# A change to a kernel

A Trainium2 kernel in raw Bass. Each change is traced through the code before it is run; then its result is given, and at the end why.

## The inputs

The reference program's inputs, by name, type and shape:

~~~text
x: float32 [128, 32, 128]
ctx_1024: float32 [128, 257, 128]
fside_BxS2_0: float32 [128, 257]
itok_BxS2_0_99: int32 [128, 257]
mask_1x1xSxS2_fk1: float32 [1, 1, 32, 257]
L0_xattn_Wq: float32 [128, 128]
L0_xattn_bq: float32 [128]
L0_xattn_Wk: float32 [128, 128]
L0_xattn_bk: float32 [128]
L0_xattn_Wv: float32 [128, 128]
L0_xattn_bv: float32 [128]
L0_xattn_Wo: float32 [128, 128]
L0_xattn_bo: float32 [128]
L0_attn_time_decay: float32 [128]
L0_attn_time_first: float32 [128]
L0_attn_key_w: float32 [128, 128]
L0_attn_value_w: float32 [128, 128]
L0_attn_recep_w: float32 [128, 128]
L0_attn_out_w: float32 [128, 128]
L0_ffn_gate_w: float32 [128, 24]
L0_ffn_gate_b: float32 [24]
L0_ffn_w1: float32 [24, 128, 512]
L0_ffn_b1: float32 [24, 512]
L0_ffn_w2: float32 [24, 512, 128]
L0_ffn_b2: float32 [24, 128]
L1_xattn_wq_w: float32 [128, 128]
L1_xattn_wq_b: float32 [128]
L1_xattn_wk_w: float32 [128, 128]
L1_xattn_wk_b: float32 [128]
L1_xattn_wv_w: float32 [128, 128]
L1_xattn_wv_b: float32 [128]
L1_xattn_dense_w: float32 [128, 128]
L1_xattn_dense_b: float32 [128]
L1_attn_Wq: float32 [128, 512]
L1_attn_Wkv: float32 [128, 1024]
L1_attn_Wo: float32 [512, 128]
L1_attn_bo: float32 [128]
L1_attn_rel_emb: float32 [32, 8]
L1_ffn_W_exp: float32 [128, 512]
L1_ffn_b_exp: float32 [512]
L1_ffn_up_weights: float32 [9, 256, 2, 2]
L1_ffn_up_bias: float32 [512]
L1_ffn_down_weights: float32 [9, 256, 2, 2]
L1_ffn_W_con: float32 [512, 128]
L1_ffn_b_con: float32 [128]
L1_ffn_down_bias: float32 [128]
L2_xattn_wq: float32 [128, 128]
L2_xattn_bq: float32 [128]
L2_xattn_wk: float32 [128, 128]
L2_xattn_bk: float32 [128]
L2_xattn_wv: float32 [128, 128]
L2_xattn_bv: float32 [128]
L2_xattn_wo: float32 [128, 128]
L2_xattn_bo: float32 [128]
L2_attn_segment_pos: int32 [8, 512]
L2_attn_a_param: float32 [128]
L2_attn_ig_w: float32 [8, 16, 16]
L2_attn_ig_b: float32 [8, 16]
L2_attn_ag_w: float32 [8, 16, 16]
L2_attn_ag_b: float32 [8, 16]
L2_ffn_Wr: float32 [128, 8]
L2_ffn_W1: float32 [8, 128, 512]
L2_ffn_b1: float32 [8, 512]
L2_ffn_W2: float32 [8, 512, 128]
L2_ffn_b2: float32 [8, 128]
L2_ffn_fw1: float32 [128, 512]
L2_ffn_fb1: float32 [512]
L2_ffn_fw2: float32 [512, 128]
L2_ffn_fb2: float32 [128]
L3_xattn_Wq: float32 [128, 128]
L3_xattn_Wk: float32 [128, 128]
L3_xattn_Wv: float32 [128, 128]
L3_xattn_Wo: float32 [128, 128]
L3_xattn_bo: float32 [128]
L3_attn_in_proj_w: float32 [384, 128]
L3_attn_in_proj_b: float32 [384]
L3_attn_out_proj_w: float32 [128, 128]
L3_attn_out_proj_b: float32 [128]
L3_ffn_gate_w: float32 [8, 128]
L3_ffn_expert_w1: float32 [8, 128, 256]
L3_ffn_expert_w2: float32 [8, 256, 128]
L3_ffn_ln_gamma: float32 [128]
L3_ffn_ln_beta: float32 [128]
~~~

## The kernel

This version passes the check below. Parts that the changes do not touch are left out, as marked.

~~~python
from contextlib import ExitStack
import concourse.bass as bass
from concourse import mybir
F32 = mybir.dt.float32
I32 = mybir.dt.int32
ACT = mybir.ActivationFunctionType
ALU = mybir.AluOpType
AX = mybir.AxisListType
P = 128
NB = 128
S = 32
KEYS = 257
TILES = NB * S // P
BPT = P // S
GT = 4
GW = GT * P
GROUPS = TILES // GT
# ... lines 18 to 22 left out
SLOTS = ["x0_q", "x0_k", "x0_v", "x0_o", "a0_v", "a0_r", "a0_o", "x1_q", "x1_k", "x1_v", "x1_o",
# ... lines 24 to 26 left out
VECS = ["x0_bq", "x0_bk", "x0_bv", "x1_bq", "x1_bk", "x1_bv", "x2_bq", "x2_bk", "x2_bv",
# ... lines 28 to 30 left out
ROWS = ["x0_bo", "x1_bo", "a1_bo", "x2_bo", "x3_bo", "a3_bo", "b_con", "down_bias", "gamma", "beta", "zero"]
# ... lines 32 to 40 left out
DMA_SIGNALS = ["loaded", "ctx_loaded", "row_loaded", "w_loaded", "w_loaded0", "w_loaded1", "ct_loaded0", "ct_loaded1", "ct_loaded2",
               "ct_loaded3", "stored", "stored0", "stored1", "stored2", "stored3"] + \
              ["rows_kept", "w2_loaded"]
POOL_DMA_SIGNALS = [f"gathered{j}" for j in range(4)] + [f"scattered{j}" for j in range(4)]
SIGNALS = ["dve_passed", "pe_passed", "act_passed", "dve_step", "act_step", "pool_step",
# ... lines 46 to 55 left out
        self.sem, self.base, self.unit = sem, base, unit
    def __call__(self, k):
        return self.sem, self.base + k * self.unit
class Signals:
    CREDIT = 16
    def __init__(self, ctx, nc):
        self.sems = {n: ctx.enter_context(nc.semaphore(n)) for n in SIGNALS + DMA_SIGNALS + POOL_DMA_SIGNALS}
# ... lines 63 to 69 left out
class Steps:
# ... lines 71 to 73 left out
    def link(self, ins):
        self.k += 1
        ins.then_inc(self.signals.sems[self.name], 1)
        self.eng.wait_ge(self.signals.sems[self.name], self.base + self.k)
    def count(self, ins):
        self.k += 1
        ins.then_inc(self.signals.sems[self.name], 1)
    def wait(self):
        self.eng.wait_ge(self.signals.sems[self.name], self.base + self.k)
    def loop(self, start, stop, per):
        return _StepLoop(self, start, stop, per)
    def close(self):
        self.signals.total[self.name] = self.base + self.k
# ... lines 87 to 100 left out
def program(nc, T, out):
    with ExitStack() as ctx:
        def sb(name, shape, dt=F32):
            return ctx.enter_context(nc.sbuf_tensor(name, shape, dt))
        sig = Signals(ctx, nc)
        B = [ctx.enter_context(nc.psum_tensor(f"bank{i}", [P, 512], F32)) for i in range(8)]
        X = sb("X", [P, TILES, P])
        XNT = sb("XNT", [P, TILES * P])
        W = sb("W", [P, len(SLOTS), P])
        V = sb("V", [P, len(VECS)])
        R = sb("R", [1, len(ROWS), P])
# ... lines 112 to 117 stand in the diff
        def hold(scope, name, shape):
            names[name] = names.get(name, 0) + 1
            return scope.enter_context(nc.sbuf_tensor(f"{name}_{names[name]}", shape, F32))
        def const(name):
            return C[:, CAT[name][0]:CAT[name][1]]
        def w(name):
            return W[:, WAT[name], :]
        def v(name):
            return V[:, VAT[name]:VAT[name] + 1]
        def r(name):
            return R[0:1, RAT[name], :]
        ident = const("ident")
# ... lines 130 to 142 stand in the diff
                    if sig.credit[n] and n != "loaded":
# ... lines 144 to 153 stand in the diff
                xn = hold(c2, "xn", [P, TILES, P]) if XN is None else XN
                var_ready, rstd_ready, stat_ready = (sig(n, 2) for n in ("var_ready", "rstd_ready", "stat_ready"))
                xa_ready, xd_ready = sig("xn_ready", NA), sig("xd_ready", GROUPS - NA)
                xnT_psum, xnT_ready = sig("xnT_psum", GROUPS), sig("xnT_ready", GROUPS)
                psum = [sig(f"proj_psum{j}", GROUPS) for j in range(len(jobs))]
                done = [sig(f"proj_done{j}", GROUPS) for j in range(len(jobs))]
                kept = sig("rows_kept", GROUPS if XN is not None else 0)
                block = c2.enter_context(nc.Block())
                def wait_normed(eng, g):
                    eng.wait_ge(*(xa_ready(g + 1) if g < NA else xd_ready(g - NA + 1)))
                @block.sync
                def _(sp):
                    if XN is not None:
                        rows = T["token_rows"].rearrange("(t p) d -> p t d", p=P)
                        for g in range(GROUPS):
                            wait_normed(sp, g)
                            sp.dma_start(rows[:, g * GT:(g + 1) * GT, :], XN[:, g * GT:(g + 1) * GT, :]).then_inc(kept.sem, 16)
                    if fetch:
                        fetch(sp)
                @block.gpsimd
                def _(pool):
                    for h in range(2):
                        hs = slice(h * HT, (h + 1) * HT)
                        pool.wait_ge(*var_ready(h + 1))
                        pool.tensor_tensor(rstd[:, hs], var[:, hs], nhalf[:], ALU.pow).then_inc(rstd_ready.sem, 1)
                @block.vector
                def _(dve):
                    st_ = Steps(dve, sig, "dve_step")
                    st_.count(dve.memset(nhalf[:], -0.5))
                    for h in range(2):
# ... lines 184 to 186 left out
                        st_.wait()
# ... lines 188 to 195 left out
                    for h in range(2):
                        hs = slice(h * HT, (h + 1) * HT)
# ... lines 198 to 201 left out
                    for k in range(GROUPS):
                        if NA + k < GROUPS:
                            for j in range(GT):
                                t = (NA + k) * GT + j
                                ins = dve.tensor_scalar(xn[:, t, :], X[:, t, :], mean[:, t:t + 1], rstd[:, t:t + 1],
                                                        ALU.subtract, ALU.mult)
                                if j < GT - 1:
# ... lines 209 to 215 stand in the diff
                                                  ALU.add, ALU.mult).then_inc(done[j].sem, 1)
                    if add_back:
                        for g in range(GROUPS):
                            wait_normed(dve, g)
                            xg = X[:, g * GT:(g + 1) * GT, :]
                            st_.count(dve.tensor_tensor(xg, xg, xn[:, g * GT:(g + 1) * GT, :], ALU.add))
                    st_.close()
                @block.scalar
                def _(act):
                    for k in range(GROUPS + 3):
                        if k < NA:
                            act.wait_ge(*stat_ready(1 if k < GROUPS // 2 else 2))
                            for t in range(k * GT, (k + 1) * GT):
                                ins = act.activation(xn[:, t, :], X[:, t, :], ACT.Identity, bias=nmr[:, t:t + 1], scale=rstd[:, t:t + 1])
                            ins.then_inc(xa_ready.sem, 1)
                        g = k - 1
                        if 0 <= g < GROUPS:
# ... lines 233 to 243 stand in the diff
                        if k < GROUPS:
                            wait_normed(pe, k)
                            pe.wait_ge(*xnT_ready(k - 1))
                            for j in range(GT):
                                ins = pe.transpose(B[k % 2][:, j * P:(j + 1) * P], xn[:, k * GT + j, :], ident)
                            ins.then_inc(xnT_psum.sem, 1)
                        g = k - 1
                        if g >= 0 and jobs:
                            pe.wait_ge(*xnT_ready(g + 1))
                            for j, (to, wt, frm, bias, scale) in enumerate(jobs):
                                pe.wait_ge(*done[j](g - 1))
                                pe.matmul(B[2 + 2 * j + g % 2][:], wt, frm[:, g * GW:(g + 1) * GW],
                                          start=True, stop=True).then_inc(psum[j].sem, 1)
        def project(jobs):
            psum = [sig(f"proj_psum{j}", 8) for j in range(len(jobs))]
            done = [sig(f"proj_done{j}", 8) for j in range(len(jobs))]
            with nc.Block() as block:
                @block.tensor
                def _(pe):
                    with pe.Fori(0, GROUPS // 2) as i:
                        for q in range(2):
                            g = i * 2 + q
                            for j, (dst, wt, src, bias, scale) in enumerate(jobs):
                                pe.wait_ge(*done[j](g - 1))
                                pe.matmul(B[2 * j + q][:], wt, src[:, bass.ds(g * GW, GW)],
                                          start=True, stop=True).then_inc(psum[j].sem, 1)
                @block.vector
                def _(dve):
                    with dve.Fori(0, GROUPS // 2) as i:
                        for q in range(2):
                            g = i * 2 + q
                            for j in (0, 2):
                                if j < len(jobs):
                                    dst, wt, src, bias, scale = jobs[j]
# ... lines 278 to 280 left out
                if len(jobs) > 1:
                    assert jobs[1][4] == 1.0
                    @block.scalar
                    def _(act):
                        with act.Fori(0, GROUPS // 2) as i:
                            for q in range(2):
                                g = i * 2 + q
                                act.wait_ge(*psum[1](g + 1))
                                act.activation(jobs[1][0][:, bass.ds(g * GW, GW)], B[2 + q][:], ACT.Identity,
                                               bias=jobs[1][3]).then_inc(done[1].sem, 1)
        def attn16(name, src, bv, bo, causal):
            with ExitStack() as c2:
                def sb2(n, shape):
                    return hold(c2, n, shape)
                QT, KT, VT = sb2("QT", [P, TILES * P]), sb2("KT", [P, TILES * P]), sb2("VT", [P, TILES * P])
                jobs = [(QT, w(name + "_q"), XNT, v(name + "_bq"), 8 ** -0.5),
# ... lines 297 to 309 left out
                q_built, v_turned, v_built = sig("q_built", 32), sig("v_turned", 32), sig("v_built", 32)
                scores, centred, exp_ready = sig("scores", 32), sig("centred", 32), sig("exp_ready", 32)
                pT_ready, av_psum = sig("pT_ready", 32), sig("av_psum", 32)
                heads_ready, y_psum, x_added = sig("heads_ready", 32), sig("y_psum", 32), sig("x_added", 32)
                copied, b_done, e_normed = sig("copied", 1), sig("b_done", 1), sig("e_done", 32)
                SB = [B[0], B[1], B[6], B[7]]
                bvh = sb2("bvh", [P, 4])
                N = TILES
# ... lines 318 to 325 left out
                def _(pool):
                    def stages(t, q, ok):
                        pool.wait_ge(*scores(t - 1))
                        tok = bass.ds(t * P, P)
# ... lines 330 to 374 left out
                def _(act):
                    def stages(t, q, ok):
# ... lines 377 to 380 left out
                        if ok(u):
# ... lines 382 to 385 left out
                            for j in range(4):
                                ins = act.activation(m[:, z, j, :], B[2 + z][:, j * P:(j + 1) * P], ACT.Identity,
                                                     bias=bvh[:, j:j + 1], scale=const("head")[:, j:j + 1])
# ... lines 389 to 391 left out
                def _(dve):
                    st_ = Steps(dve, sig, "dve_step")
# ... lines 394 to 398 left out
                    dve.tensor_scalar(bvh[:], const("head"), v(bv), None, ALU.mult).then_inc(b_done.sem, 1)
                    def turn(t, q):
                        dve.wait_ge(*v_built(t - 1))
                        dve.transpose(vt[:, q, :], VT[:, bass.ds(t * P, P)]).then_inc(v_turned.sem, 1)
                    def stages(t, q, ok):
                        if ok(t):
# ... lines 405 to 409 left out
                            dve.tensor_tensor(sv, sv, mx[:, q, :].unsqueeze(2).to_broadcast([P, 16, S]),
                                              ALU.subtract).then_inc(centred.sem, 1)
                        u, z = t - 3, 1 - q
                        if ok(u):
                            dve.wait_ge(*y_psum(u + 1))
                            xt_ = X[:, bass.ds(u, 1), :]
                            dve.tensor_tensor(xt_, xt_, B[4 + z][:, 0:P].unsqueeze(1), ALU.add).then_inc(x_added.sem, 1)
                        if ok(t + 1):
                            turn(t + 1, 1 - q)
                        if ok(t):
                            dve.wait_ge(*exp_ready(t + 1))
                            sv = SB[t % 4][:].rearrange("p (g k) -> p g k", k=S)
                            st_.link(dve.tensor_reduce(sm[:, q, :], sv, AX.X, ALU.add))
                            st_.link(dve.reciprocal(sm[:, q, :], sm[:, q, :]))
                            dve.tensor_tensor(e[:, q, :].rearrange("p (g k) -> p g k", k=S), sv,
                                              sm[:, q, :].unsqueeze(2).to_broadcast([P, 16, S]), ALU.mult).then_inc(e_normed.sem, 1)
                            dve.wait_ge(*e_normed(t + 1))
                            dve.wait_ge(*av_psum(t - 1))
                            dve.transpose(pt[:, q, :], e[:, q, :]).then_inc(pT_ready.sem, 1)
                    run(dve, stages, 3)
                    st_.close()
        def rwkv():
            with ExitStack() as c2:
# ... lines 433 to 618 stand in the diff
                bias = hold(c2, "bias", [P, E])
                block = c2.enter_context(nc.Block())
                HT_ = TILES // 2
                @block.tensor
                def _(pe):
                    if bias_row is not None:
                        pe.matmul(B[2][:, 0:E], ones_row, bias_row, start=True, stop=True)
                    for h in range(2):
                        for j in range(HT_):
                            t = h * HT_ + j
                            ins = pe.matmul(B[h][:, j * E:(j + 1) * E], XNT[:, t * P:(t + 1) * P], gw, start=True, stop=True)
                        ins.then_inc(logits.sem, 1)
                @block.vector
                def _(dve):
                    st_ = Steps(dve, sig, "dve_step")
# ... lines 634 to 643 left out
                    st_.wait()
# ... lines 645 to 654 left out
        def route(kind, E, gw, bias_row, chosen):
            with ExitStack() as c2:
                def sb2(n, shape):
                    return hold(c2, n, shape)
# ... lines 659 to 664 left out
                a_done, b_done = sig("a_done", 1), sig("b_done", 1)
                c_done, d_done = (sig(n, E if kind == "capacity" else 0) for n in ("c_done", "d_done"))
                block = c2.enter_context(nc.Block())
                @block.scalar
                def _(act):
                    act.wait_ge(*a_done(1))
                    if kind == "pairs":
                        act.activation(m2[:], m2[:], ACT.Exp).then_inc(b_done.sem, 1)
                    else:
                        act.activation(G[:], G[:], ACT.Exp).then_inc(b_done.sem, 1)
                if kind == "capacity":
                    @block.tensor
                    def _(pe):
                        for e in range(E):
                            pe.wait_ge(*c_done(e + 1))
                            pe.matmul(B[0][:, 0:TILES], const("upto"), elig[:], start=True, stop=True)
                            pe.matmul(B[1][:, 0:TILES], const("ones"), elig[:], start=True, stop=True)\
                                .then_inc(d_done.sem, 1)
                @block.vector
                def _(dve):
                    st_ = Steps(dve, sig, "dve_step")
# ... lines 686 to 749 left out
                def sb2(n, shape):
                    return hold(c2, n, shape)
# ... lines 752 to 776 left out
                def _(sp):
                    def body(e, h, s, last):
                        sp.wait_ge(*down_psum(8 * (e - 1)))
                        sp.dma_start(W1[:, s, :], w1[bass.ds(e, 1)].rearrange("e p f -> p (e f)")).then_inc(w_loaded[s].sem, 16)
                        sp.dma_start(B1[:, s, :], b1[bass.ds(e, 1)].rearrange("e p c -> p (e c)")).then_inc(w_loaded[s].sem, 16)
                        sp.dma_start(W2[:, s], w2[bass.ds(e, 1)].rearrange("e (c p) n -> p (e c) n", p=P)).then_inc(w_loaded[s].sem, 16)
                    if ready is None:
                        over_experts(sp, body)
# ... lines 785 to 854 left out
                def sb2(n, shape):
                    return hold(c2, n, shape)
# ... lines 857 to 869 left out
                    def _(pe):
                        pe.wait_ge(*row_loaded(2))
                        for k in range(S):
                            ins = pe.matmul(B[0][:, 8 * k:8 * k + 8], hot[:, k * P:(k + 1) * P], emb[:], start=True, stop=True)
                        ins.then_inc(a_done.sem, 1)
# ... lines 875 to 980 left out
                    st_ = Steps(dve, sig, "dve_step")
# ... lines 982 to 1022 left out
                def sb2(n, shape):
                    return hold(c2, n, shape)
# ... lines 1025 to 1053 left out
                    st_ = Steps(dve, sig, "dve_step")
# ... lines 1055 to 1125 left out
                def sb2(n, shape):
                    return hold(c2, n, shape)
# ... lines 1128 to 1226 left out
                                act.sem_inc(sig.sems["act_passed"], 1)
# ... lines 1228 to 1261 left out
                def _(sp):
                    for gr in range(GROUPS):
                        if gr >= RING:
                            sp.wait_ge(*x_added(gr - RING + 1))
                        for k in range(K):
                            sp.dma_start(yg[:, gr % RING, k], outs[:, k, gr * GT:(gr + 1) * GT, :]).then_inc(back[gr % RING].sem, 16)
                @block.vector
                def _(dve):
                    st_ = Steps(dve, sig, "dve_step")
# ... lines 1271 to 1287 left out
        def moe(kind, E, K, FC, blocks, gw, bias_row, w1, b1, w2, b2, add_back, Y=None):
            with ExitStack() as c0:
                def sb2(n, shape):
                    return hold(c0, n, shape)
# ... lines 1292 to 1331 left out
                def _(act):
                    act.wait_ge(*a_done(1))
                    act.activation(fs[:], fs[:], ACT.Ln).then_inc(ln_done.sem, 1)
                @block.vector
                def _(dve):
                    st_ = Steps(dve, sig, "dve_step")
# ... lines 1338 to 1349 left out
                def sb2(n, shape):
                    return hold(c2, n, shape)
# ... lines 1352 to 1538 left out
                    st_ = Steps(dve, sig, "dve_step")
# ... lines 1540 to 1612 left out
        def butterfly_ffn():
            H2 = 512
            with ExitStack() as c2:
                def sb2(n, shape):
                    return hold(c2, n, shape)
                W1, W2, B1 = sb2("W1", [P, 1, H2]), sb2("W2", [P, 1, 4, P]), sb2("B1", [P, 1, 4])
                with ExitStack() as c3:
# ... lines 1620 to 1638 left out
                    b_done, c_done, d_done = (sig(n, 1) for n in ("b_done", "c_done", "d_done"))
                    block = c3.enter_context(nc.Block())
                    @block.sync
                    def _(sp):
                        sp.wait_ge(*b_done(1))
                        for k in range(4):
                            sp.dma_start(ubt[k * S:(k + 1) * S, :], ub[:, 0, 4 * k:4 * k + 4]).then_inc(spread.sem, 16)
# ... lines 1646 to 1654 left out
                        st_ = Steps(dve, sig, "dve_step")
# ... lines 1656 to 1692 left out
                    def _(pe):
                        pe.matmul(B[2][:, 0:P], ones_row, r("b_con"), start=True, stop=False)
                        pe.matmul(B[2][:, 0:P], ones_row, r("down_bias"), start=False, stop=True)
                        pe.wait_ge(*c_done(1))
                        for c in range(4):
                            ins = pe.transpose(B[0][:, c * P:(c + 1) * P], D[:, c * P:(c + 1) * P], ident)
                        ins.then_inc(d_done.sem, 1)
                experts(1, 4, X, None, None, None, None, ready=(W1, W2, B1))
        def norm_affine_add(Y):
            with ExitStack() as c2:
                def sb2(n, shape):
                    return hold(c2, n, shape)
# ... lines 1705 to 1707 left out
                var_ready, rstd_ready, a_done = sig("var_ready", 1), sig("rstd_ready", 1), sig("a_done", 1)
                x_added, stored = sig("x_added", 8), sig("stored", 8)
                block = c2.enter_context(nc.Block())
                @block.tensor
                def _(pe):
                    pe.matmul(B[0][:, 0:P], ones_row, r("gamma"), start=True, stop=True)
                    pe.matmul(B[0][:, P:2 * P], ones_row, r("beta"), start=True, stop=True).then_inc(a_done.sem, 1)
                @block.scalar
                def _(act):
                    st_ = Steps(act, sig, "act_step")
                    act.wait_ge(*var_ready(1))
                    st_.link(act.activation(var[:], var[:], ACT.Ln))
                    act.activation(rstd[:], var[:], ACT.Exp, scale=-0.5).then_inc(rstd_ready.sem, 1)
                    st_.close()
                @block.vector
                def _(dve):
                    st_ = Steps(dve, sig, "dve_step")
# ... lines 1725 to 1739 left out
                    with st_.loop(0, GROUPS // 2, 12) as i:
                        for q in range(2):
# ... lines 1742 to 1746 left out
                            st_.wait()
                            st_.link(dve.tensor_tensor(yn[:, q], yn[:, q], gb[:, 0, :].unsqueeze(1).to_broadcast([P, GT, P]), ALU.mult))
                            st_.link(dve.tensor_tensor(yn[:, q], yn[:, q], gb[:, 1, :].unsqueeze(1).to_broadcast([P, GT, P]), ALU.add))
                            xg = X[:, bass.ds(g * GT, GT), :]
                            dve.tensor_tensor(xg, xg, yn[:, q], ALU.add).then_inc(x_added.sem, 1)
                    st_.close()
                @block.sync
                def _(sp):
                    with sp.Fori(0, GROUPS) as g:
                        sp.wait_ge(*x_added(g + 1))
                        sp.dma_start(ot[:, bass.ds(g * GT, GT), :], X[:, bass.ds(g * GT, GT), :]).then_inc(stored.sem, 16)
                    sp.wait_ge(*stored(8))
        with ExitStack() as c0:
            ctx0 = hold(c0, "ctx0", [P, TILES * P])
            ctx_loaded = sig("ctx_loaded", 1)
            norm(fetch=lambda sp: sp.dma_start(ctx0[:], T["ctx_causal"]).then_inc(ctx_loaded.sem, 16))
            with nc.Block() as block:
# ... lines 1764 to 1770 stand in the diff
        key_rows()
        xattn("x1")
        attn8()
        butterfly_ffn()
        xattn("x2")
        rglru()
        moe("capacity", 9, 2, 4, 2 * TILES + 9 - 1, GW2[:], None, T["L2_w1"], T["L2_b1"], T["L2_w2"], T["L2_b2"], False)
        xattn("x3")
        attn16("a3", XNT, "a3_bv", "a3_bo", False)
        with ExitStack() as c0:
            Y = hold(c0, "Y", [P, TILES, P])
            moe("first", 8, 1, 2, TILES + 8 - 1, GW3[:], None, T["L3_w1"], T["L3_b1"], T["L3_w2"], None, False, Y)
# ... lines 1783 to 1877 left out
def kernel(**inputs):
# ... lines 1879 to 1883 left out
    T = {}
    feed = {}
    for name, a in arrays.items():
        a = np.ascontiguousarray(a)
        feed[f"in_{name}"] = a
        T[name] = nc.dram_tensor(f"in_{name}", a.shape, mybir.dt.from_np(a.dtype), kind="ExternalInput").ap()
    for name in ("rows_x2", "rows_x3", "rows_keep"):
        T[name] = nc.dram_tensor(name, (NB, KEYS), F32).ap()
    T["token_rows"] = nc.dram_tensor("token_rows", (TILES * P, P), F32).ap()
# ... lines 1893 to 1897 left out
~~~

## The check

Each version is built for the chip and then run in the instruction-level simulator with its race detector on. The run must end, and the outputs must be finite and agree with the reference within bounds. A version can fail by a data race, a semaphore race, a deadlock, NaN or inf, wrong values, a read of memory that it has not written, or a refusal by the build. The simulator fills memory that was never written with NaN and refuses most reads of bytes that still belong to an earlier tile.

## Change 1, to the kernel above

~~~diff
--- before.py
+++ after.py
@@ -112,6 +112,9 @@
         C = sb("C", [P, NCONST])
         GW0, GW2, GW3 = sb("GW0", [P, 24]), sb("GW2", [P, 8]), sb("GW3", [P, 8])
         GB = sb("GB", [1, 24])
+        RW, decay = sb("RW", [P, 2, S]), sb("decay", [P, 16, S])
+        recur = sb("recur", [P, S])
+        lru = sb("lru", [P, 4])
         mean = sb("mean", [P, TILES])
         rstd = sb("rstd", [P, TILES])
         names = {}
@@ -130,13 +133,18 @@
         ones_row = C[0:1, CAT["ones"][0]:CAT["ones"][0] + P]
         xt = T["x"].rearrange("(t b) s d -> (b s) t d", b=BPT)
         ot = out.rearrange("(t b) s d -> (b s) t d", b=BPT)
-        loaded, rest_loaded = sig("loaded", 2), sig("w_loaded1", 7)
-        with nc.Block() as block:
+        loaded, rest_loaded, vecs_loaded = sig("loaded", 2), sig("w_loaded1", 6), sig("w_loaded0", 1)
+        with ExitStack() as c1, nc.Block() as block:
+            pp, relu_td, low, bb, den = (hold(c1, n, [P, wd]) for n, wd in (("pp", S + 1), ("relu_td", S), ("low", S), ("bb", S + 1), ("den", S)))
+            ex = hold(c1, "ex", [P, 4, S])
+            c_done, d_done, a_done, b_done = (sig(n, 1) for n in ("c_done", "d_done", "a_done", "b_done"))
+            td, tf = v("time_decay"), v("time_first")
             @block.sync
             def _(sp):
+                sp.dma_start(V[:], T["vecs"]).then_inc(vecs_loaded.sem, 16)
                 for dst, src in ((X, xt), (C, T["consts"])):
                     sp.dma_start(dst[:], src).then_inc(loaded.sem, 16)
-                for dst, src in ((W, T["weights"]), (V, T["vecs"]), (R, T["rows"]), (GW0, T["gate0"]), (GB, T["gate0_b"]),
+                for dst, src in ((W, T["weights"]), (R, T["rows"]), (GW0, T["gate0"]), (GB, T["gate0_b"]),
                                  (GW2, T["gate2"]), (GW3, T["gate3"])):
                     sp.dma_start(dst[:], src).then_inc(rest_loaded.sem, 16)
                 for n, s in sig.sems.items():
@@ -144,10 +152,57 @@
                         sp.sem_inc(s, sig.credit[n])
                 sp.sem_inc(sig.sems["loaded"], sig.credit["loaded"])
                 sp.wait_ge(*loaded(2))
-        def norm(add_back=False, XN=None, fetch=None, jobs=()):
+            @block.scalar
+            def _(act):
+                st_ = Steps(act, sig, "act_step")
+                act.wait_ge(*vecs_loaded(1))
+                st_.link(act.activation(lru[:, 0:1], v("a_param"), ACT.Abs))
+                st_.link(act.activation(lru[:, 0:1], lru[:, 0:1], ACT.Exp, scale=-1.0))
+                act.activation(lru[:, 0:1], lru[:, 0:1], ACT.Ln, bias=1.0).then_inc(c_done.sem, 1)
+                act.wait_ge(*a_done(1))
+                act.activation(ex[:], ex[:], ACT.Exp).then_inc(b_done.sem, 1)
+                st_.close()
+            @block.vector
+            def _(dve):
+                st_ = Steps(dve, sig, "dve_step")
+                p0 = pp[:, 0:S]
+                st_.count(dve.memset(pp[:, 0:1], -10000.0))
+                st_.count(dve.memset(low[:], -3.0e38))
+                st_.count(dve.memset(bb[:, 0:1], 0.0))
+                st_.count(dve.memset(decay[:], 0.0))
+                st_.count(dve.memset(lru[:, 3:4], 0.0))
+                st_.count(dve.memset(relu_td[:], 0.0))
+                st_.wait()
+                dve.wait_ge(*vecs_loaded(1))
+                st_.link(dve.tensor_scalar(relu_td[:], relu_td[:], td, None, ALU.max))
+                st_.link(dve.tensor_tensor_scan(pp[:, 1:S + 1], relu_td[:], low[:], pp[:, 0:1], ALU.add, ALU.max))
+                for k, x in ((0, tf), (2, td)):
+                    st_.link(dve.tensor_scalar(ex[:, k + 1, :], p0, x, None, ALU.add))
+                    st_.link(dve.tensor_tensor(den[:], p0, ex[:, k + 1, :], ALU.max))
+                    st_.count(dve.tensor_tensor(ex[:, k, :], p0, den[:], ALU.subtract))
+                    ins = dve.tensor_tensor(ex[:, k + 1, :], ex[:, k + 1, :], den[:], ALU.subtract)
+                    st_.link(ins) if k == 0 else ins.then_inc(a_done.sem, 1)
+                dve.wait_ge(*b_done(1))
+                st_.link(dve.tensor_tensor_scan(bb[:, 1:S + 1], ex[:, 2, :], ex[:, 3, :], bb[:, 0:1], ALU.mult, ALU.add))
+                st_.link(dve.tensor_tensor(den[:], ex[:, 0, :], bb[:, 0:S], ALU.mult))
+                st_.link(dve.tensor_tensor(den[:], den[:], ex[:, 1, :], ALU.add))
+                st_.link(dve.tensor_scalar(den[:], den[:], 1e-6, None, ALU.add))
+                st_.link(dve.reciprocal(den[:], den[:]))
+                st_.count(dve.tensor_tensor(RW[:, 0, :], ex[:, 0, :], den[:], ALU.mult))
+                st_.count(dve.tensor_tensor(RW[:, 1, :], ex[:, 1, :], den[:], ALU.mult))
+                st_.count(dve.tensor_copy(recur[:], ex[:, 3, :]))
+                st_.link(dve.tensor_copy(decay[:, :, 1:S], ex[:, 2, 0:S - 1].unsqueeze(1).to_broadcast([P, 16, S - 1])))
+                dve.wait_ge(*c_done(1))
+                st_.link(dve.tensor_scalar(lru[:, 3:4], lru[:, 3:4], v("a_param"), None, ALU.max))
+                st_.link(dve.tensor_tensor(lru[:, 3:4], lru[:, 3:4], lru[:, 0:1], ALU.add))
+                st_.count(dve.tensor_scalar(lru[:, 0:1], lru[:, 3:4], -8.0, None, ALU.mult))
+                st_.count(dve.tensor_scalar(lru[:, 1:2], lru[:, 3:4], -16.0, None, ALU.mult))
+                st_.link(dve.tensor_scalar(lru[:, 2:3], lru[:, 3:4], 8.0, None, ALU.mult))
+                st_.close()
+        def norm(add_back=False, XN=None, fetch=None, jobs=(), gates=()):
             with ExitStack() as c2:
                 HT = TILES // 2
-                NA = (5, 6, 5, 6)[len(jobs)]
+                NA = (5, 6, 5, 6)[len(jobs)] if len(gates) < 2 else 2
                 st = hold(c2, "stats", [P, TILES, 6])
                 var, dif, nmr = (hold(c2, n, [P, TILES]) for n in ("var", "dif", "nmr"))
                 nhalf = hold(c2, "nhalf", [P, HT])
@@ -209,7 +264,7 @@
                                     st_.count(ins)
                             ins.then_inc(xd_ready.sem, 1)
                         for j in (0, 2):
-                            if j < len(jobs):
+                            if j < len(jobs) and j not in gates:
                                 to, wt, frm, bias, scale = jobs[j]
                                 dve.wait_ge(*psum[j](k + 1))
                                 dve.tensor_scalar(to[:, k * GW:(k + 1) * GW], B[2 + 2 * j + k % 2][:], bias, scale,
@@ -233,11 +288,13 @@
                             act.wait_ge(*xnT_psum(g + 1))
                             act.copy(XNT[:, g * GW:(g + 1) * GW], B[g % 2][:]).then_inc(xnT_ready.sem, 1)
                         g = k - 3
-                        if len(jobs) > 1 and 0 <= g < GROUPS:
-                            to, wt, frm, bias, scale = jobs[1]
-                            assert scale == 1.0
-                            act.wait_ge(*psum[1](g + 1))
-                            act.activation(to[:, g * GW:(g + 1) * GW], B[4 + g % 2][:], ACT.Identity, bias=bias).then_inc(done[1].sem, 1)
+                        for j in (0, 1):
+                            if (j == 1 or j in gates) and j < len(jobs) and 0 <= g < GROUPS:
+                                to, wt, frm, bias, scale = jobs[j]
+                                assert scale == 1.0
+                                act.wait_ge(*psum[j](g + 1))
+                                act.activation(to[:, g * GW:(g + 1) * GW], B[2 + 2 * j + g % 2][:],
+                                               ACT.Sigmoid if j in gates else ACT.Identity, bias=bias).then_inc(done[j].sem, 1)
                 @block.tensor
                 def _(pe):
                     for k in range(GROUPS + 1):
@@ -433,186 +490,122 @@
                 def sb2(n, shape):
                     return hold(c2, n, shape)
                 VT, RT = sb2("VT", [P, TILES * P]), sb2("RT", [P, TILES * P])
-                norm(jobs=[(VT, w("a0_v"), XNT, v("zero"), 1.0), (RT, w("a0_r"), XNT, v("zero"), 1.0)])
-                pp = sb2("pp", [P, S + 1])
-                relu_td = sb2("relu_td", [P, S])
-                low = sb2("low", [P, S])
-                ex = sb2("ex", [P, 4, S])
-                bb = sb2("bb", [P, S + 1])
-                den = sb2("den", [P, S])
-                decay = sb2("decay", [P, 16, S])
+                norm(jobs=[(VT, w("a0_v"), XNT, v("zero"), 1.0), (RT, w("a0_r"), XNT, v("zero"), 1.0)], gates=(1,))
                 ub = sb2("ub", [P, 16, S])
                 aa = sb2("aa", [P, 16, S])
                 y = sb2("y", [P, 2, 16, S])
-                a_done, b_done = sig("a_done", 1), sig("b_done", 1)
-                exp_ready, scan_ready = sig("exp_ready", 8), sig("scan_ready", 8)
+                scan_ready = sig("scan_ready", 8)
                 y_psum, x_added = sig("y_psum", 8), sig("x_added", 8)
                 block = c2.enter_context(nc.Block())
-                td, tf = v("time_decay"), v("time_first")
+                def per_batch(ap, n):
+                    return ap.unsqueeze(1).to_broadcast([P, 16, n])
                 @block.vector
                 def _(dve):
                     st_ = Steps(dve, sig, "dve_step")
-                    p0 = pp[:, 0:S]
-                    st_.count(dve.memset(pp[:, 0:1], -10000.0))
-                    st_.count(dve.memset(low[:], -3.0e38))
-                    st_.count(dve.memset(bb[:, 0:1], 0.0))
-                    st_.count(dve.memset(ub[:], 0.0))
-                    st_.count(dve.memset(decay[:], 0.0))
-                    st_.count(dve.memset(relu_td[:], 0.0))
-                    st_.wait()
-                    st_.link(dve.tensor_scalar(relu_td[:], relu_td[:], td, None, ALU.max))
-                    st_.link(dve.tensor_tensor_scan(pp[:, 1:S + 1], relu_td[:], low[:], pp[:, 0:1], ALU.add, ALU.max))
-                    for k, x in ((0, tf), (2, td)):
-                        st_.link(dve.tensor_scalar(ex[:, k + 1, :], p0, x, None, ALU.add))
-                        st_.link(dve.tensor_tensor(den[:], p0, ex[:, k + 1, :], ALU.max))
-                        st_.count(dve.tensor_tensor(ex[:, k, :], p0, den[:], ALU.subtract))
-                        ins = dve.tensor_tensor(ex[:, k + 1, :], ex[:, k + 1, :], den[:], ALU.subtract)
-                        st_.link(ins) if k == 0 else ins.then_inc(a_done.sem, 1)
-                    dve.wait_ge(*b_done(1))
-                    st_.link(dve.tensor_tensor_scan(bb[:, 1:S + 1], ex[:, 2, :], ex[:, 3, :], bb[:, 0:1], ALU.mult, ALU.add))
-                    st_.link(dve.tensor_tensor(den[:], ex[:, 0, :], bb[:, 0:S], ALU.mult))
-                    st_.link(dve.tensor_tensor(den[:], den[:], ex[:, 1, :], ALU.add))
-                    st_.link(dve.tensor_scalar(den[:], den[:], 1e-6, None, ALU.add))
-                    st_.link(dve.reciprocal(den[:], den[:]))
-                    st_.count(dve.tensor_tensor(ex[:, 0, :], ex[:, 0, :], den[:], ALU.mult))
-                    st_.count(dve.tensor_tensor(ex[:, 1, :], ex[:, 1, :], den[:], ALU.mult))
-                    st_.link(dve.tensor_copy(decay[:, :, 1:S], ex[:, 2, 0:S - 1].unsqueeze(1).to_broadcast([P, 16, S - 1])))
-                    def add(g, q):
-                        dve.wait_ge(*y_psum(g + 1))
-                        xg = X[:, bass.ds(g * GT, GT), :]
-                        dve.tensor_tensor(xg, xg, B[q][:].rearrange("p (t d) -> p t d", t=GT), ALU.add)\
-                            .then_inc(x_added.sem, 1)
-                    def body(g, q):
-                        vg = VT[:, bass.ds(g * GW, GW)].rearrange("p (b s) -> p b s", s=S)
-                        st_.link(dve.tensor_tensor(ub[:, :, 1:S], vg[:, :, 0:S - 1],
-                                                   ex[:, 3, 0:S - 1].unsqueeze(1).to_broadcast([P, 16, S - 1]), ALU.mult))
-                        st_.link(dve.tensor_tensor_scan(aa[:].rearrange("p b s -> p (b s)"), decay[:].rearrange("p b s -> p (b s)"),
-                                                        ub[:].rearrange("p b s -> p (b s)"), 0.0, ALU.mult, ALU.add))
-                        st_.link(dve.tensor_tensor(aa[:], aa[:], ex[:, 0, :].unsqueeze(1).to_broadcast([P, 16, S]), ALU.mult))
-                        dve.wait_ge(*y_psum(g - 1))
-                        st_.link(dve.tensor_tensor(y[:, q], vg, ex[:, 1, :].unsqueeze(1).to_broadcast([P, 16, S]), ALU.mult))
-                        st_.link(dve.tensor_tensor(y[:, q], y[:, q], aa[:], ALU.add))
-                        dve.wait_ge(*exp_ready(g + 1))
-                        dve.tensor_tensor(y[:, q], y[:, q], RT[:, bass.ds(g * GW, GW)].rearrange("p (b s) -> p b s", s=S), ALU.mult)\
-                            .then_inc(scan_ready.sem, 1)
-                    with st_.loop(0, GROUPS // 2, 10) as i:
-                        for q in range(2):
-                            body(i * 2 + q, q)
-                            add(i * 2 + q, q)
+                    st_.link(dve.memset(ub[:, :, 0:1], 0.0))
+                    flat = "p b s -> p (b s)"
+                    for k in range(GROUPS + 1):
+                        g, q = k, k % 2
+                        if g < GROUPS:
+                            vg = VT[:, g * GW:(g + 1) * GW].rearrange("p (b s) -> p b s", s=S)
+                            st_.link(dve.tensor_tensor(ub[:, :, 1:S], vg[:, :, 0:S - 1], per_batch(recur[:, 0:S - 1], S - 1), ALU.mult))
+                            st_.link(dve.tensor_tensor_scan(aa[:].rearrange(flat), decay[:].rearrange(flat), ub[:].rearrange(flat),
+                                                            0.0, ALU.mult, ALU.add))
+                            st_.link(dve.tensor_tensor(aa[:], aa[:], per_batch(RW[:, 0, :], S), ALU.mult))
+                            dve.wait_ge(*y_psum(g - 1))
+                            st_.link(dve.tensor_tensor(y[:, q], vg, per_batch(RW[:, 1, :], S), ALU.mult))
+                            st_.link(dve.tensor_tensor(y[:, q], y[:, q], aa[:], ALU.add))
+                            dve.tensor_tensor(y[:, q], y[:, q], RT[:, g * GW:(g + 1) * GW].rearrange("p (b s) -> p b s", s=S), ALU.mult)\
+                                .then_inc(scan_ready.sem, 1)
+                        g = k - 1
+                        if g >= 0:
+                            dve.wait_ge(*y_psum(g + 1))
+                            xg = X[:, g * GT:(g + 1) * GT, :]
+                            dve.tensor_tensor(xg, xg, B[g % 2][:].rearrange("p (t d) -> p t d", t=GT), ALU.add).then_inc(x_added.sem, 1)
                     st_.close()
-                @block.scalar
-                def _(act):
-                    act.wait_ge(*a_done(1))
-                    act.activation(ex[:], ex[:], ACT.Exp).then_inc(b_done.sem, 1)
-                    with act.Fori(0, GROUPS) as g:
-                        rg = RT[:, bass.ds(g * GW, GW)]
-                        act.activation(rg, rg, ACT.Sigmoid).then_inc(exp_ready.sem, 1)
                 @block.tensor
                 def _(pe):
-                    with pe.Fori(0, GROUPS // 2) as i:
-                        for q in range(2):
-                            g = i * 2 + q
-                            pe.wait_ge(*scan_ready(g + 1))
-                            pe.wait_ge(*x_added(g - 1))
-                            for j in range(GT):
-                                ins = pe.matmul(B[q][:, j * P:(j + 1) * P],
-                                                y[:, q].rearrange("p b s -> p (b s)")[:, j * P:(j + 1) * P],
-                                                w("a0_o"), start=True, stop=True)
-                            ins.then_inc(y_psum.sem, 1)
+                    for g in range(GROUPS):
+                        q = g % 2
+                        pe.wait_ge(*scan_ready(g + 1))
+                        pe.wait_ge(*x_added(g - 1))
+                        for j in range(GT):
+                            ins = pe.matmul(B[q][:, j * P:(j + 1) * P], y[:, q].rearrange("p b s -> p (b s)")[:, j * P:(j + 1) * P],
+                                            w("a0_o"), start=True, stop=True)
+                        ins.then_inc(y_psum.sem, 1)
         def rglru():
             with ExitStack() as c2:
                 def sb2(n, shape):
                     return hold(c2, n, shape)
-                GX, GA = sb2("GX", [P, TILES * P]), sb2("GA", [P, TILES * P])
-                norm(jobs=[(GX, w("a2_i"), XNT, v("ig_b"), 1.0), (GA, w("a2_a"), XNT, v("ag_b"), 1.0)])
-                cp = sb2("cp", [P, 4])
-                inner, first = sb2("inner", [P, 16, S]), sb2("first", [P, 16, S])
-                a2, ash, p, u = (sb2(n, [P, 2, 16, S]) for n in ("a2", "ash", "p", "u"))
-                gx = sb2("gx", [P, 2, 16, S])
-                a_done, b_done = sig("a_done", 1), sig("b_done", 1)
-                exp_ready, d_done, e_done = sig("exp_ready", 8), sig("d_done", 8), sig("e_done", 8)
-                copied, y_done = sig("copied", 8), sig("sums_ready", 8)
+                GX, GA = sb2("GX", [P, TILES * P]), sb2("GA", [P, 1 + TILES * P])
+                gate_a = GA[:, 1:1 + TILES * P]
+                norm(jobs=[(GX, w("a2_i"), XNT, v("ig_b"), 1.0), (gate_a, w("a2_a"), XNT, v("ag_b"), 1.0)], gates=(0, 1))
+                A2, CS = sb2("A2", [P, TILES * P]), sb2("CS", [P, TILES * P])
+                inner = sb2("inner", [P, 16, S])
+                p, ip = sb2("p", [P, 2, GW]), sb2("ip", [P, 2, GW])
+                a2_ready, less_ready, log_ready, root_ready = (sig(n, 8) for n in ("exp_ready", "e_done", "d_done", "sums_ready"))
+                gx_ready, cs_ready, p_ready = sig("q_built", 8), sig("centred", 8), sig("probs_ready", 8)
                 scan_ready, y_psum, x_added = sig("scan_ready", 8), sig("y_psum", 8), sig("x_added", 8)
                 block = c2.enter_context(nc.Block())
-                flat = "p b s -> p (b s)"
+                def tok(g):
+                    return slice(g * GW, (g + 1) * GW)
+                @block.gpsimd
+                def _(pool):
+                    for g in range(GROUPS):
+                        pool.tensor_tensor(GX[:, tok(g)], GX[:, tok(g)], XNT[:, tok(g)], ALU.mult).then_inc(gx_ready.sem, 1)
                 @block.scalar
                 def _(act):
-                    st_ = Steps(act, sig, "act_step")
-                    st_.link(act.activation(cp[:, 0:1], v("a_param"), ACT.Abs))
-                    st_.link(act.activation(cp[:, 0:1], cp[:, 0:1], ACT.Exp, scale=-1.0))
-                    act.activation(cp[:, 0:1], cp[:, 0:1], ACT.Ln, bias=1.0).then_inc(a_done.sem, 1)
-                    st_.close()
-                    with act.Fori(0, GROUPS) as g:
-                        tok = bass.ds(g * GW, GW)
-                        act.activation(GX[:, tok], GX[:, tok], ACT.Sigmoid)
-                        act.activation(GA[:, tok], GA[:, tok], ACT.Sigmoid).then_inc(exp_ready.sem, 1)
-                    act.wait_ge(*b_done(1))
-                    with st_.loop(0, GROUPS // 2, 2) as i:
-                        for q in range(2):
-                            g = i * 2 + q
-                            ga = GA[:, bass.ds(g * GW, GW)].rearrange("p (b s) -> p b s", s=S)
-                            act.wait_ge(*exp_ready(g + 1))
-                            act.wait_ge(*scan_ready(g - 1))
-                            act.sem_inc(sig.sems["act_passed"], 1)
-                            act.activation(a2[:, q], ga, ACT.Exp, scale=cp[:, 2:3]).then_inc(d_done.sem, 1)
-                            act.activation(ash[:, q], ga, ACT.Exp, scale=cp[:, 1:2]).then_inc(copied.sem, 1)
-                            act.wait_ge(*e_done(g + 1))
-                            st_.link(act.activation(a2[:, q], a2[:, q], ACT.Ln))
-                            act.activation(a2[:, q], a2[:, q], ACT.Exp, scale=0.5).then_inc(y_done.sem, 1)
-                    st_.close()
+                    for g in range(GROUPS):
+                        act.activation(A2[:, tok(g)], gate_a[:, tok(g)], ACT.Exp, scale=lru[:, 1:2]).then_inc(a2_ready.sem, 1)
+                    for g in range(GROUPS):
+                        act.wait_ge(*less_ready(g + 1))
+                        act.activation(A2[:, tok(g)], A2[:, tok(g)], ACT.Ln, scale=-1.0).then_inc(log_ready.sem, 1)
+                    act.wait_ge(*log_ready(GROUPS))
+                    for g in range(GROUPS):
+                        act.activation(A2[:, tok(g)], A2[:, tok(g)], ACT.Exp, scale=0.5).then_inc(root_ready.sem, 1)
+                        act.wait_ge(*cs_ready(g + 1))
+                        act.wait_ge(*scan_ready(g - 1))
+                        act.wait_ge(*y_psum(g - 1))
+                        act.activation(ip[:, g % 2, :], CS[:, tok(g)], ACT.Exp, scale=lru[:, 2:3])
+                        act.activation(p[:, g % 2, :], CS[:, tok(g)], ACT.Exp, scale=lru[:, 0:1]).then_inc(p_ready.sem, 1)
                 @block.vector
                 def _(dve):
                     st_ = Steps(dve, sig, "dve_step")
-                    st_.count(dve.memset(inner[:], 1.0))
-                    st_.count(dve.memset(first[:], 0.0))
-                    st_.wait()
-                    st_.count(dve.memset(inner[:, :, 0:1], 0.0))
-                    st_.count(dve.memset(first[:, :, 0:1], 1.0))
-                    st_.link(dve.memset(cp[:, 3:4], 0.0))
-                    dve.wait_ge(*a_done(1))
-                    st_.link(dve.tensor_scalar(cp[:, 3:4], cp[:, 3:4], v("a_param"), None, ALU.max))
-                    st_.link(dve.tensor_tensor(cp[:, 3:4], cp[:, 3:4], cp[:, 0:1], ALU.add))
-                    st_.count(dve.tensor_scalar(cp[:, 1:2], cp[:, 3:4], -8.0, None, ALU.mult))
-                    dve.tensor_scalar(cp[:, 2:3], cp[:, 3:4], -16.0, None, ALU.mult).then_inc(b_done.sem, 1)
-                    with st_.loop(0, GROUPS // 2, 20) as i:
-                        for q in range(2):
-                            g = i * 2 + q
-                            tok = bass.ds(g * GW, GW)
-                            dve.wait_ge(*exp_ready(g + 1))
-                            st_.link(dve.tensor_tensor(gx[:, q].rearrange(flat), GX[:, tok], XNT[:, tok], ALU.mult))
-                            dve.wait_ge(*d_done(g + 1))
-                            st_.link(dve.tensor_scalar(a2[:, q], a2[:, q], -1.0, 1.0, ALU.mult, ALU.add))
-                            dve.tensor_scalar(a2[:, q], a2[:, q], 1e-7, None, ALU.max).then_inc(e_done.sem, 1)
-                            dve.wait_ge(*copied(g + 1))
-                            st_.count(dve.tensor_copy(u[:, q, :, 1:S], ash[:, q, :, 0:S - 1]))
-                            st_.link(dve.memset(u[:, q, :, 0:1], 0.0))
-                            st_.link(dve.tensor_tensor_scan(p[:, q].rearrange(flat), u[:, q].rearrange(flat),
-                                                            first[:].rearrange(flat), 0.0, ALU.mult, ALU.add))
-                            st_.link(dve.tensor_scalar(p[:, q], p[:, q], 1e-7, None, ALU.max))
-                            st_.link(dve.reciprocal(u[:, q], p[:, q]))
-                            dve.wait_ge(*y_done(g + 1))
-                            st_.link(dve.tensor_tensor(gx[:, q], gx[:, q], a2[:, q], ALU.mult))
-                            st_.link(dve.tensor_tensor(u[:, q], u[:, q], gx[:, q], ALU.mult))
-                            dve.wait_ge(*y_psum(g - 1))
-                            st_.link(dve.tensor_tensor_scan(gx[:, q].rearrange(flat), inner[:].rearrange(flat),
-                                                            u[:, q].rearrange(flat), 0.0, ALU.mult, ALU.add))
-                            dve.tensor_tensor(p[:, q], p[:, q], gx[:, q], ALU.mult).then_inc(scan_ready.sem, 1)
+                    st_.count(dve.memset(GA[:, 0:1], 0.0))
+                    st_.link(dve.memset(inner[:], 1.0))
+                    st_.link(dve.memset(inner[:, :, 0:1], 0.0))
+                    keeps = inner[:].rearrange("p b s -> p (b s)")
+                    for g in range(GROUPS):
+                        dve.tensor_tensor_scan(CS[:, tok(g)], GA[:, tok(g)], keeps, 0.0, ALU.add, ALU.mult).then_inc(cs_ready.sem, 1)
+                        dve.wait_ge(*a2_ready(g + 1))
+                        dve.tensor_scalar(A2[:, tok(g)], A2[:, tok(g)], 1.0, -1e-7, ALU.subtract, ALU.min).then_inc(less_ready.sem, 1)
+                    for k in range(GROUPS + 1):
+                        g, q = k, k % 2
+                        if g < GROUPS:
+                            dve.wait_ge(*gx_ready(g + 1))
+                            dve.wait_ge(*root_ready(g + 1))
+                            st_.link(dve.tensor_tensor(GX[:, tok(g)], GX[:, tok(g)], A2[:, tok(g)], ALU.mult))
+                            dve.wait_ge(*p_ready(g + 1))
+                            st_.link(dve.scalar_tensor_tensor(out=GX[:, tok(g)], in0=ip[:, q, :], scalar=1e7, in1=GX[:, tok(g)],
+                                                              op0=ALU.min, op1=ALU.mult))
+                            st_.link(dve.tensor_tensor_scan(A2[:, tok(g)], keeps, GX[:, tok(g)], 0.0, ALU.mult, ALU.add))
+                            dve.scalar_tensor_tensor(out=p[:, q, :], in0=p[:, q, :], scalar=1e-7, in1=A2[:, tok(g)],
+                                                     op0=ALU.max, op1=ALU.mult).then_inc(scan_ready.sem, 1)
+                        g = k - 1
+                        if g >= 0:
                             dve.wait_ge(*y_psum(g + 1))
-                            xg = X[:, bass.ds(g * GT, GT), :]
-                            dve.tensor_tensor(xg, xg, B[q][:].rearrange("p (t d) -> p t d", t=GT), ALU.add)\
-                                .then_inc(x_added.sem, 1)
+                            xg = X[:, g * GT:(g + 1) * GT, :]
+                            dve.tensor_tensor(xg, xg, B[g % 2][:].rearrange("p (t d) -> p t d", t=GT), ALU.add).then_inc(x_added.sem, 1)
                     st_.close()
                 @block.tensor
                 def _(pe):
-                    with pe.Fori(0, GROUPS // 2) as i:
-                        for q in range(2):
-                            g = i * 2 + q
-                            pe.wait_ge(*scan_ready(g + 1))
-                            pe.wait_ge(*x_added(g - 1))
-                            for j in range(GT):
-                                ins = pe.transpose(B[q][:, j * P:(j + 1) * P],
-                                                   p[:, q].rearrange(flat)[:, j * P:(j + 1) * P], ident)
-                            ins.then_inc(y_psum.sem, 1)
+                    for g in range(GROUPS):
+                        q = g % 2
+                        pe.wait_ge(*scan_ready(g + 1))
+                        pe.wait_ge(*x_added(g - 1))
+                        for j in range(GT):
+                            ins = pe.transpose(B[q][:, j * P:(j + 1) * P], p[:, q, j * P:(j + 1) * P], ident)
+                        ins.then_inc(y_psum.sem, 1)
         def gate_logits(G, E, gw, bias_row):
             with ExitStack() as c2:
                 logits = sig("logits", 2)
@@ -1764,7 +1757,7 @@
                 @block.sync
                 def _(sp):
                     sp.wait_ge(*ctx_loaded(1))
-                    sp.wait_ge(*rest_loaded(7))
+                    sp.wait_ge(*rest_loaded(6))
             attn16("x0", ctx0, "x0_bv", "x0_bo", True)
         rwkv()
         moe("pairs", 24, 2, 4, 2 * TILES + 24 - 1, GW0[:], GB[:], T["L0_w1"], T["L0_b1"], T["L0_w2"], T["L0_b2"], True)
~~~

### Trace

1. Hunks in order.
 - Setup adds persistent RW, decay, recur, lru.
 - The load block moves V to `w_loaded0`, cuts `rest_loaded` from 7 to 6, adds c1 scratch (pp, relu_td, low, bb, den, ex), takes `c_done, d_done, a_done, b_done` with count 1, and gains scalar and vector bodies.
 - `norm` gains `gates`, with NA = 2 for two gates, and scalar evacuation with Sigmoid from banks 2 to 5.
 - `rwkv` loses its precompute, Sigmoid loop and `exp_ready`; its loops are unrolled.
 - `rglru` is rewritten over GX, GA (one extra column), A2, CS, p, ip, with renamed signals and a GpSimd multiply.
 - The later sync block waits `rest_loaded(6)`.

2. Load counts. V has its own +16 on `vecs_loaded`; X and C give two on `loaded`; W, R, GW0, GB, GW2, GW3 give six on `rest_loaded`. The later `rest_loaded(6)` matches. Closed.

3. Can the credit increments from sync satisfy a wait early? `sp.sem_inc(s, sig.credit[n])` runs beside the new bodies. `vecs_loaded(1)` asks for the credit of `w_loaded0` plus 16, and only 16 from the DMA plus all of the credit make that. The Trainium skill says that only the full DMA count means the data landed, and the full sum is required here. `act_step` first asks 17: credit 16 plus one link. `dve_step` asks 22 after six counts. Each wait needs every increment issued so far, so no subset meets it.

4. New scalar body. Abs and Exp on `lru[:, 0:1]` are linked, and the Ln after them raises `c_done`. It then waits `a_done(1)`, runs Exp on ex, and raises `b_done`. Vector raises `a_done` before its `dve.wait_ge(*b_done(1))` and waits `c_done(1)` much later. No cycle among these. V is read only after `vecs_loaded(1)` on both engines.

5. New vector body. The memsets of pp, low, bb, decay, `lru[:, 3:4]`, relu_td are counted and waited. At k=0 the counted `ex[:, 0]` and linked `ex[:, 1]` finish before den is rewritten at k=2. At k=2 `ex[:, 2]` is only counted, and `a_done` rides on the following `ex[:, 3]`. The Vector queue is strict FIFO, and these two are successive writers on it; the older code has the same sequence, which alone proves nothing, but the later instruction reads only ex and den, so no read-after-write rests on it. RW, recur and decay are covered by the next link. lru columns 0 and 1 are counted and the final link waits for both. The with-statement closes the block before c1 frees its scratch.

6. Ledger of the four signals taken there. `c_done`: one increment (Ln). `a_done`: one (`ins.then_inc(a_done.sem, 1)` at k=2). `b_done`: one (Exp). `d_done`: the entire load block is in the diff plus one shared line, and nothing increments `d_done`. Does that matter?

7. Signal accounting. A wait is `self.base + k * self.unit`; names are shared across phases on one hardware semaphore; `Steps.close` stores `self.signals.total[self.name] = self.base + self.k`. The body of the `sig(...)` call is left out. The printed callers show its second argument reserves increments: `sig("rows_kept", GROUPS if XN is not None else 0)`, and `sig(n, E if kind == "capacity" else 0) for n in ("c_done", "d_done")`, which ask for zero exactly where nothing increments; `xn_ready` and `xd_ready` take NA and GROUPS - NA. So `sig("d_done", 1)` moves the next base up by one while the semaphore stays put.

8. Follow it to a printed wait. With credit 16 for illustration, the next base for `d_done` is 17 while its value is 16. `moe("pairs")`, if it routes with its kind, reserves zero. Butterfly takes one, and tensor raises it by one through `ins.then_inc(d_done.sem, 1)`: a consumer of `d_done(1)` would ask one more than the value; that consumer line is left out. In `rglru`, `log_ready` is the third of `"exp_ready", "e_done", "d_done", "sums_ready"` with count 8. Whatever phases lie between, if balanced, leave value = base - 1. Scalar raises it eight times, at g=0, a middle g=4, and g=7, reaching base + 7. Then `act.wait_ge(*log_ready(GROUPS))` asks base + 8. No later `d_done` increment comes until this phase ends. Scalar stops; `root_ready(1)` never comes, vector stops on it, tensor stops on `scan_ready(1)`. This is a hang on every schedule, here at the latest.

9. `norm` with gates. For rglru, NA=2: scalar normalises groups 0 and 1, vector groups 2 to 7, matching `xd_ready` count 6. Job 0 leaves vector through `j not in gates`; scalar takes banks 2/3 and 4/5 and raises `done[0]` and `done[1]` eight times each. Tensor waits `done[j](g - 1)` before reusing a bank. For rwkv, job 0 stays on vector and RT gets Sigmoid on scalar. Both closed.

10. `rwkv` ordering. RT, VT, RW, recur and decay are written in earlier blocks. ub column 0 is memset and columns 1 to 31 are written each trip; aa is linked. At g=2, y slot 0 is overwritten after `y_psum(1)`, the read of group 0. Bank 0 is rewritten after `x_added(1)`. At k=8 only the last add runs. Closed.

11. `rglru` memory apart from the count. GA column 0 is memset and linked before the scans. At g=2, p and ip slot 0 wait `scan_ready(1)` and `y_psum(1)`. A2 is overwritten by the scan after `root_ready`. GpSimd touches GX and XNT, both SBUF, and vector waits `gx_ready`. The Exp of CS with scale `lru[:, 2:3]` is clamped to 1e7 only after the Exp, so its range is a value question the printed lines cannot settle; it lies after the hang.

12. Forecast: the orders, slots and banks hold, but `d_done` is reserved once and never raised, so a later `d_done` wait, at the latest `log_ready(GROUPS)`, stays one short. The reservation reading is inferred from the callers, which is the remaining doubt. A hang is expected.

Verdict before the run: it deadlocks (chance of passing: 7 in 100).

### Result

The version deadlocked.

~~~text
DeadlockException: Deadlock detected!
simulate(): machine quiescent with 6 timeline(s) still parked — deadlock:
  The program has branches, so an instruction said to be still to come may never run.
  Core 0: SP is stuck at I-6412 (DMACopy, kernel.py:1319): b_done (Sem164) is 20 and must be >= 21. ACT I-13940 (Activation, kernel.py:667) would add 1, but comes 701 instructions after I-6438, where ACT is stuck; 9 more instructions would add to it.
  Core 0: DVE is stuck at I-6433 (TensorScalarPtr, kernel.py:1338): d_done (Sem166) is 17 and must be >= 18. ACT I-13414 (Activation, kernel.py:562) would add 1, but comes 622 instructions after I-6438, where ACT is stuck; 16 more instructions would add to it.
  Core 0: PL is stuck at I-6446 (EventSemaphore, just before kernel.py:233): barrier_Pool_Activation_PE_DVE_SP_gather (Sem96) is 2 and must be >= 4. ACT I-6667 (Drain, just after kernel.py:289) would add 1, but comes 35 instructions after I-6438, where ACT is stuck; 117 more instructions would add to it.
  Core 0: PE is stuck at I-6440 (EventSemaphore, just before kernel.py:305): barrier_Pool_Activation_PE_DVE_SP_release (Sem97) is 0 and must be >= 1. PL I-6447 (EventSemaphore, just before kernel.py:233) would add 4, but comes 1 instruction after I-6446, where PL is stuck; 29 more instructions would add to it.
  ... the rest is left out
~~~

## Trying a fix

Steps 6 to 8 found it: the load block reserves `d_done` once and raises it never. DVE's entry, 17 against 18, is that missing one, met earlier than `log_ready(GROUPS)`, at a left-out wait. SP's `b_done`, 20 against 21, likely follows from DVE's stop. Only the reservation must go.

~~~diff
--- before.py
+++ after.py
@@ -138,5 +138,5 @@
             pp, relu_td, low, bb, den = (hold(c1, n, [P, wd]) for n, wd in (("pp", S + 1), ("relu_td", S), ("low", S), ("bb", S + 1), ("den", S)))
             ex = hold(c1, "ex", [P, 4, S])
-            c_done, d_done, a_done, b_done = (sig(n, 1) for n in ("c_done", "d_done", "a_done", "b_done"))
+            c_done, a_done, b_done = (sig(n, 1) for n in ("c_done", "a_done", "b_done"))
             td, tf = v("time_decay"), v("time_first")
             @block.sync
~~~

The load block then reserves only `c_done`, `a_done` and `b_done`, each raised once, so the next `d_done` base matches its value. Its bodies never use `d_done`. The printed signals of `rwkv` and `rglru` balance at eight. No memory or order changes. What remains is a second fault behind the hang: the rewritten `rglru` has not run yet, and its values, through the Exp of CS and the 1e7 clamp, are untested. Chance of passing: 87 in 100.

The patched version passed the check.

The run confirms that the unpaid `d_done` reservation was the only thing in this change that failed the check; the patched version was not run on a chip. The patch cures the fault: bases and values agree again, no wait is added or loosened, and no overlap or part of the change is given up. Raising `d_done` once in the load block would also balance the count, for no consumer. The hunks were not tested one by one. That SP's wait follows from DVE's stop is a guess at left-out lines, and the try marks it likely.

## Why change 1 failed

The deciding rule comes from the code: a wait asks `self.base + k * self.unit` on a semaphore that all phases share, so each phase must raise a name that a later phase waits on exactly as often as it reserves it. The body of `sig` is left out; the printed callers and the one-line repair support this reading. Before the change the load block reserved no `d_done`, and `rglru` reserved eight and raised eight. A chip would hang too: the wait can never be met, which the Trainium skill's page on debugging hangs gives as a usual cause.

The trace in hindsight. The forecast was right. Step 6 decided it, by listing increments per name and finding none for `d_done`; step 7 turned that into a base one too high. Step 5 is wrong that no read-after-write rests on Vector's order: Scalar's Exp reads all of `ex`, `ex[:, 2]` included, on an `a_done` that only the next Vector write raises. The patched version keeps that sequence, so the check accepts it. Step 8 said "at the latest", and the run stopped sooner, in lines left out. Step 7 rested on the unprinted body of `sig`, and step 3 on a credit of 16; the message agrees with the first, and with a credit of 16 for `d_done`. The patched version's pass settles that nothing else in the change fails this check, including the value range that step 11 left open.

To carry over. When a code block moves and its signals are declared anew, check each reserved count against the increments that block really makes, because with shared semaphores and running bases a surplus reservation leaves later waits on that name short and hangs a later phase that waits for its last increment.
